# A change to a kernel

A Trainium2 kernel in raw Bass. Each change is traced through the code before it is run; then its result is given, and at the end why.

## The inputs

The reference program's inputs, by name, type and shape:

~~~text
L0_attn_x: float32 [2, 512, 512]
L0_attn_w_q: float32 [512, 512]
L0_attn_w_k: float32 [512, 512]
L0_attn_w_v: float32 [512, 512]
L0_attn_w_o: float32 [512, 512]
L0_ffn_gate_w: float32 [1376, 512]
L0_ffn_up_w: float32 [1376, 512]
L0_ffn_down_w: float32 [512, 1376]
L0_ffn_gate_scale: float32 []
L0_ffn_up_scale: float32 []
L0_ffn_down_scale: float32 []
L1_attn_in_proj_w: float32 [18560, 512]
L1_attn_conv_w: float32 [10240, 1, 4]
L1_attn_conv_b: float32 [10240]
L1_attn_dt_bias: float32 [128]
L1_attn_A_log: float32 [128]
L1_attn_D: float32 [128]
L1_attn_norm_w: float32 [8192]
L1_attn_out_w: float32 [512, 8192]
L1_ffn_lora_A: float32 [8, 16, 512]
L1_ffn_lora_B: float32 [8, 512, 16]
L1_ffn_W: float32 [512, 512]
L1_ffn_bias: float32 [512]
L1_ffn_lora_weights: float32 [8]
~~~

## The kernel

This version passes the check below. Parts that the changes do not touch are left out, as marked.

~~~python
from contextlib import ExitStack
import concourse.bass as bass
import numpy as np
from concourse import mybir
F32 = mybir.dt.float32
F32R = mybir.dt.float32r
ALU = mybir.AluOpType
ACT = mybir.ActivationFunctionType
AX = mybir.AxisListType
P = 128
B, L, D = 2, 512, 512
T = B * L
# ... lines 13 to 15 left out
NQUAD = NH // HQ * B
# ... lines 17 to 25 left out
H, HP, N, G = 128, 64, 128, 8
INTER = H * HP
CONV = INTER + 2 * G * N
CS = 128
NTOK = T // CS
NC = L // CS
HU = 8
CU = HU * HP // P
# ... lines 34 to 40 stand in the diff
V_NW = V_D + INTER // P
V_OB = V_NW + INTER // P
V_DTB = V_OB + KT
# ... lines 44 to 54 left out
def after(eng, sem, value):
    if not isinstance(value, int) or value > 0:
        eng.wait_ge(sem, value)
class Feed:
    def __init__(self, nc, ctx, name, slots, raw_slots, used, side="left", home=None):
# ... lines 60 to 64 left out
        self.hi = ctx.enter_context(nc.sbuf_tensor(f"{name}_hi", [P, slots, 512], F32R, side=side))
        self.lo = ctx.enter_context(nc.sbuf_tensor(f"{name}_lo", [P, slots, 512], F32R, side=side))
        self.arrived = [ctx.enter_context(nc.semaphore(f"{name}_arrived{s}")) for s in range(raw_slots)]
        self.hi_done = ctx.enter_context(nc.semaphore(f"{name}_hi_done"))
        self.lo_done = ctx.enter_context(nc.semaphore(f"{name}_lo_done"))
# ... lines 70 to 84 left out
    def split_hi(self, act, base, n, rounds, scale=None):
# ... lines 86 to 88 left out
        if scale is None:
            i = act.activation(self.hi[:, n % self.slots, :], src, ACT.Copy)
        else:
            i = act.activation(self.hi[:, n % self.slots, :], src, ACT.Copy, scale=scale)
# ... lines 93 to 107 left out
def emit_constants(nc, ctx, c):
# ... lines 109 to 111 left out
    with nc.Block() as block:
        @block.gpsimd
        def _(pool):
            pool.memset(c.ident[:], 0.0).then_inc(ready, 1)
            pool.memset(c.ones[:], 1.0).then_inc(ready, 1)
# ... lines 117 to 130 left out
def emit_first_norm(nc, c, x_load, x, xhi, xlo, feed, ps):
    with ExitStack() as ctx:
        sem = lambda n: ctx.enter_context(nc.semaphore(f"ln0_{n}"))
        stats_done, var_done, std_done, rstd_done, normed, turned, hi_done, lo_done = map(
            sem, "stats_done var_done std_done rstd_done normed turned hi_done lo_done".split())
# ... lines 136 to 149 left out
        def _(pe):
            for t in range(NTOK):
                pe.wait_ge(normed, t + 1)
                after(pe, lo_done, t - slots + 1)
                for k in range(KT):
                    mm = pe.transpose(ps[:, t % slots, k, :], x[:, t, k * P:(k + 1) * P], c.ident[:])
                mm.then_inc(turned, 1)
        @block.scalar
        def _(act):
            for t in range(NTOK + 2):
                if t < NTOK:
                    act.wait_ge(var_done, t + 1)
                    act.activation(rs[:, t:t + 1], mv[:, t, 1:2], ACT.Sqrt, bias=c.eps[:, 0:1]
                                   ).then_inc(std_done, 1)
                if t >= 2:
                    act.wait_ge(turned, t - 1)
                    act.activation(xhi[:, :, tokens(t - 2)], ps[:, (t - 2) % slots, :, :], ACT.Copy
# ... lines 167 to 169 left out
        def _(dve):
            def moments(t):
# ... lines 172 to 174 left out
                dve.bn_aggr(mv[:, t, :], stats[:, t, :]).then_inc(var_done, 1)
# ... lines 176 to 181 left out
            def low(t):
                dve.wait_ge(hi_done, t + 1)
                dve.tensor_tensor(xlo[:, :, tokens(t)], ps[:, t % slots, :, :],
                                  xhi[:, :, tokens(t)].bitcast(F32), ALU.subtract).then_inc(lo_done, 1)
            for t in range(NTOK + 2):
# ... lines 187 to 190 left out
                if t >= 2:
                    low(t - 2)
# ... lines 193 to 195 left out
class Stacks:
    def __init__(self, nc, ctx):
# ... lines 198 to 202 left out
        self.qs = sb("qs", [P, NB, HQ // 2, L], F32R)
        self.ks = sb("ks", [P, NB, HQ // 2, L], F32R)
        self.vs = sb("vs", [P, 2, NC, HQ, 32])
# ... lines 206 to 211 left out
    def stack(self, sp, c, it, i):
# ... lines 213 to 215 left out
        for row, dst, side, part in ((0, self.qs, 0, 0), (1, self.qs, 0, 0), (2, self.qs, 0, 1),
                                     (0, self.ks, 1, 0), (1, self.ks, 1, 1), (2, self.ks, 1, 0)):
            for half in range(2):
                src = c.qk_rows[part, side, bass.ds(r + half * 2 * DK, 2 * DK), i % 2 * L:(i % 2 + 1) * L]
# ... lines 220 to 222 left out
    def row_step(self, pe, rows, it, i, u, deep):
# ... lines 224 to 228 left out
        for half in range(2):
            at = slice(half * HALF, half * HALF + KSTACK)
            mm = pe.matmul(rows[:, u % deep, half, :], self.qs[at, i, u // 4, qt * P:(qt + 1) * P],
                           self.ks[at, i, u // 4, :], start=True, stop=True)
        mm.then_inc(self.row_sum, 1)
# ... lines 234 to 247 left out
def emit_qkv(nc, c, w, xhi, xlo, st, feed, tile_done):
    with ExitStack() as ctx:
# ... lines 250 to 255 left out
        ps = ctx.enter_context(nc.psum_tensor("qkv_ps", [P, 3, B, L], F32))
        pv = ctx.enter_context(nc.psum_tensor("qkv_pv", [P, 2, 512], F32))
# ... lines 258 to 287 left out
        def _(pe):
            for n in range(nqk):
# ... lines 290 to 293 left out
                for b in range(B):
                    for k in range(KT):
                        mm = product(pe, ps[:, n % 3, b, :], feed.hi[:, s, k * P:(k + 1) * P],
                                     feed.lo[:, s, k * P:(k + 1) * P], xhi[:, k, b * L:(b + 1) * L],
                                     xlo[:, k, b * L:(b + 1) * L], k == 0, k == KT - 1)
                mm.then_inc(tile_done, 1)
            for t in range(NTOK):
                if t >= 2:
                    pe.wait_ge(v_out, t - 1)
                for k in range(KT):
# ... lines 304 to 306 left out
                    mm = product(pe, pv[:, t % 2, :], xhi[:, k, t * P:(t + 1) * P],
                                 xlo[:, k, t * P:(t + 1) * P], feed.hi[:, s, :], feed.lo[:, s, :],
                                 k == 0, k == KT - 1)
                mm.then_inc(v_sum, 1)
# ... lines 311 to 315 left out
        def _(act):
            def hi(n):
                act.wait_ge(tile_done, n + 1)
                after(act, parts_out[n % NR], n // NR * 32)
                act.activation(qk_hi[:, n % NR, :], ps[:, n % 3, :, :].rearrange("p b t -> p (b t)"),
                               ACT.Copy, scale=scale[n]).then_inc(qk_h, 1)
# ... lines 322 to 326 left out
            for t in range(NTOK):
                act.wait_ge(v_sum, t + 1)
                act.activation(v[:, t, :], pv[:, t % 2, :], ACT.Copy).then_inc(v_out, 1)
# ... lines 330 to 345 left out
def emit_attention(nc, c, w, xhi, xlo, st, h, feed, tile_done, out_moved):
    with ExitStack() as ctx:
# ... lines 348 to 361 left out
        rows = ctx.enter_context(nc.psum_tensor("att_rows", [P, 1, 2, L], F32))
        keys = ctx.enter_context(nc.psum_tensor("att_keys", [P, 2, L], F32))
        pvs = ctx.enter_context(nc.psum_tensor("att_pv", [P, L], F32))
        ptr = ctx.enter_context(nc.psum_tensor("att_tr", [P, 512], F32))
        gu = ctx.enter_context(nc.psum_tensor("att_gu", [P, B, L], F32))
# ... lines 367 to 371 left out
        def products(kk, last):
# ... lines 373 to 445 left out
        def _(pe):
            def turn(it, i):
# ... lines 448 to 460 left out
            def pv(it, i, kt):
# ... lines 462 to 466 left out
                for j in range(HQ):
                    mm = pe.matmul(pvs[32 * j:32 * j + 32, :], vs[:, i % 2, kt, j, :],
                                   pt[:, kt % 2, j, :], start=(kt == 0), stop=(kt == NC - 1))
                mm.then_inc(pv_step, 1)
            def gate_up(it, m):
# ... lines 472 to 479 left out
                mm = pe.matmul(gu[:, b, :], wlo if p == 0 else whi, alo if p == 1 else ahi,
                               start=(k == 0 and p == 0), stop=(k == KT - 1 and p == 2))
                if k == KT - 1 and p == 2:
                    mm.then_inc(half_done if b == 0 else tile_done, 1)
# ... lines 484 to 504 left out
        def _(dve):
            def low(it, i):
                n = it * NB + i
                dve.wait_ge(neg_hi, n + 1)
                if not isinstance(it, int) or it > 0 or i >= 2:
                    dve.wait_ge(max_in[(i + 2) % NB], (it + (0 if i < 2 else 1)) * 4 * 16)
                dve.tensor_tensor(nml[:, i % 2, :], ptr[0:HQ * 4, 0:P], nmh[:, i % 2, :].bitcast(F32),
                                  ALU.subtract).then_inc(neg_lo, 1)
            def out(it, i):
                n = it * NB + i
                dve.wait_ge(pv_step, n * NC + NC)
# ... lines 516 to 559 left out
        def _(act):
            def high(it, i):
# ... lines 562 to 565 left out
                act.activation(nmh[:, i % 2, :], ptr[0:HQ * 4, 0:P], ACT.Copy).then_inc(neg_hi, 1)
# ... lines 567 to 572 left out
            def gate(it, nn, b):
                n = tile(it, nn)
                act.wait_ge(half_done if b == 0 else tile_done, n + 1)
                dst = h[:, bass.ds(it * PER + nn // 2, 1), b * L:(b + 1) * L].rearrange("p j t -> p (j t)")
# ... lines 577 to 597 left out
def emit_down(nc, c, w, xhi, xlo, h, feed, tile_done, att_moved, dt_feed, ssm_feed):
    with ExitStack() as ctx:
        sem = lambda n: ctx.enter_context(nc.semaphore(f"down_{n}"))
        (h_hi_done, h_lo_done, recip, normed, a_hi_done, a_lo_done, o_hi_done, x_in, summed, added,
         stats_done, var_done, std_done, rstd_done, scaled, turned, hi_done, lo_done, x_turned, x_copied) = map(
            sem, ("h_hi_done h_lo_done recip normed a_hi_done a_lo_done o_hi_done x_in summed added "
                  "stats_done var_done std_done rstd_done scaled turned hi_done lo_done x_turned x_copied").split())
# ... lines 605 to 614 left out
        x1 = h[:, 0:4, :].rearrange("p j t -> p (j t)").rearrange("p (n d) -> p n d", n=NTOK)
# ... lines 616 to 618 left out
        ps = ctx.enter_context(nc.psum_tensor("down_ps", [P, NTOK, D], F32))
# ... lines 620 to 625 left out
        def _(sp):
# ... lines 627 to 646 left out
            sp.dma_start(x1, c.x_rows.rearrange("(n p) d -> p n d", p=P)).then_inc(x_in, 16)
# ... lines 648 to 653 left out
        def _(pe):
            for k in range(FT):
# ... lines 656 to 659 left out
                for t in range(NTOK):
                    mm = product(pe, ps[:, t, :], h_hi[:, k % 2, tokens(t)], h_lo[:, k % 2, tokens(t)],
                                 feed.hi[:, q, :], feed.lo[:, q, :], k == 0, False)
                mm.then_inc(tile_done, 1)
            def turn_norm(t):
                pe.wait_ge(scaled, t + 1)
                for k in range(KT):
                    mm = pe.transpose(turned_tile(t)[:, k, :], xn[:, t % 2, k * P:(k + 1) * P], c.ident[:])
                mm.then_inc(turned, 1)
            def turn_sum(t):
                pe.wait_ge(lo_done, t + 1)
                for k in range(KT):
                    mm = pe.transpose(turned_tile(t)[:, k, :], x1[:, t, k * P:(k + 1) * P], c.ident[:])
                mm.then_inc(x_turned, 1)
            for t in range(NTOK):
                for k in range(KT):
# ... lines 676 to 678 left out
                    mm = product(pe, ps[:, t, :], a_hi[:, k, tokens(t)], a_lo[:, k, tokens(t)],
                                 o_hi[:, k, :], o_lo[:, k, :], False, k == KT - 1)
                mm.then_inc(summed, 1)
# ... lines 682 to 689 left out
        def _(act):
            def h_high(k):
                after(act, tile_done, FIRST + k - 1 if k >= 2 else 0)
                act.activation(h_hi[:, k % 2, :], h[:, k, :], ACT.Copy).then_inc(h_hi_done, 1)
            def a_high(k):
                act.wait_ge(normed, k + 1)
                act.activation(a_hi[:, k, :], parts(k)[:, 0, :], ACT.Copy).then_inc(a_hi_done, 1)
            def o_high(k):
                n = OUT + k
                act.wait_ge(feed.arrived[n % feed.raw_slots], (n // feed.raw_slots + 1) * 16)
                act.activation(o_hi[:, k, :], feed.raw[:, n % feed.raw_slots, :], ACT.Copy).then_inc(o_hi_done, 1)
            h_high(0)
            for k in range(FT):
# ... lines 703 to 706 left out
                elif k + 2 < FT + KT:
# ... lines 708 to 714 left out
            for t in range(NTOK + 2):
                if 1 <= t <= NTOK:
                    act.wait_ge(turned, t)
                    act.activation(xhi[:, :, tokens(t - 1)], turned_tile(t - 1), ACT.Copy).then_inc(hi_done, 1)
                if t < NTOK:
                    act.wait_ge(var_done, t + 1)
                    act.activation(rs[:, t:t + 1], mv[:, t, 1:2], ACT.Sqrt, bias=c.eps[:, 0:1]
                                   ).then_inc(std_done, 1)
                if t >= 2:
                    act.wait_ge(x_turned, t - 1)
                    after(act, x_out[t % 2], (t - 2) // 2 * 16)
                    act.activation(xt[:, t % 2, :, :], turned_tile(t - 2), ACT.Copy).then_inc(x_copied, 1)
        @block.vector
        def _(dve):
# ... lines 729 to 756 left out
            def add(t):
                if t == 0:
                    dve.wait_ge(x_in, 16)
                dve.wait_ge(summed, t + 1)
                dve.tensor_tensor(x1[:, t, :], x1[:, t, :], ps[:, t, :], ALU.add).then_inc(added, 1)
                dve.wait_ge(added, t + 1)
                dve.bn_stats(stats[:, t, :], x1[:, t, :]).then_inc(stats_done, 1)
                dve.wait_ge(stats_done, t + 1)
                dve.bn_aggr(mv[:, t, :], stats[:, t, :]).then_inc(var_done, 1)
            def scale(t):
# ... lines 767 to 770 left out
                dve.tensor_scalar(xn[:, t % 2, :], x1[:, t, :], mv[:, t, 0:1], rs[:, t:t + 1],
                                  ALU.subtract, ALU.mult).then_inc(scaled, 1)
            def low(t):
                dve.wait_ge(hi_done, t + 1)
                dve.tensor_tensor(xlo[:, :, tokens(t)], turned_tile(t), xhi[:, :, tokens(t)].bitcast(F32),
                                  ALU.subtract).then_inc(lo_done, 1)
            for t in range(NTOK):
                add(t)
                if t >= 1:
                    low(t - 1)
                scale(t)
            low(NTOK - 1)
# ... lines 783 to 793 left out
def emit_ssm(nc, c, w, xhi, xlo, feed, tile_done, dt_feed, dt_tile):
    with ExitStack() as ctx:
        sem = lambda n: ctx.enter_context(nc.semaphore(f"ssm_{n}"))
        (tap_done, taps, conv_done, x_done, gate_done, turned, xp_done, xw_done,
         seg_done, exp_done, cecl_done, st_done, y_done, states_done, decayed,
         state_done, t2_done, g_done, sq_done, sqa_done, sqs_done, cb_sum, cb_done,
         bt_turned, bt_done, c_copied, var_sum, var_done, var_out) = map(
            sem, (
# ... lines 802 to 804 left out
                "bt_turned bt_done c_copied var_sum var_done var_out").split())
# ... lines 806 to 831 left out
        sqs = sb("sqs", [P, 2, T])
# ... lines 833 to 841 left out
        pp = ctx.enter_context(nc.psum_tensor("ssm_pp", [P, 2, B, L], F32))
        p_y = ctx.enter_context(nc.psum_tensor("ssm_py", [P, 2, CU, CS], F32))
        p_state = ctx.enter_context(nc.psum_tensor("ssm_pstate", [P, CU * P], F32))
        p_turn = ctx.enter_context(nc.psum_tensor("ssm_turn", [P, CU * P], F32))
        block = ctx.enter_context(nc.Block())
        NS = 2 * NTOK
        NDE = 2 * B * (NC - 2)
        NCA = 2 * B * (NC - 1)
        NE = len(ENTRIES)
        NCV = sum(e[0] in "xBC" for e in ENTRIES)
        NG = 2 * CU
# ... lines 853 to 862 stand in the diff
        is_tile = lambda e: is_conv(e) or is_gate(e)
        def place(g, e):
            return (g, e) if e < NE else (g + 1, e - NE)
        def rank(e, test):
            return sum(test(i) for i in range(e))
        def real(g, e, ahead=0):
            g, e = place(g, e)
            r = rank(e, is_tile) + ahead
            return (g, r) if r < GT else (g + 1, r - GT)
        def exists(r, last):
            return not (last and isinstance(r[0], int) and r[0] >= G) or r[1] < NPRE
# ... lines 874 to 877 left out
        def conv_col(g, e):
            k, i = kind(e), int(ENTRIES[e][1:]) if kind(e) == "x" else 0
            ct = g * (2 * CU) + i if k == "x" else g + (INTER // P + "BC".index(k) * G)
            return ct * 5 + V_CONV
        def col(at, n=1):
            return c.vec[:, bass.ds(at, n)]
        def tile_dst(e):
            if kind(e) in "BC":
                return bc[:, "BC".index(kind(e)), :]
            i = int(ENTRIES[e][1:])
            return (xc if kind(e) == "x" else gt)[:, i // CU, i % CU, :]
        def unit_of(e):
            return int(ENTRIES[e][1:]) // CU
        def dt_bank(i):
            return (p_y[:, 0, :, :], p_state[:].rearrange("p (k t) -> p k t", k=NC), p_y[:, 1, :, :],
                    p_turn[:].rearrange("p (k t) -> p k t", k=NC))[i % 4]
        def slot(e):
            return pp[:, e % 2, :, :].rearrange("p b t -> p (b t)")
        def before(g, s, d):
            if s >= d:
                return g, s - d
            return None if isinstance(g, int) and g == 0 else (g - 1, s - d + NS)
# ... lines 900 to 903 left out
        def carry(s):
            return s // NC * (NC - 1) + max(s % NC - 1, 0)
        def carried(s):
# ... lines 907 to 913 stand in the diff
        def passes(eng, body):
            body(0, False)
            with eng.Fori(1, G - 1) as g:
# ... lines 917 to 919 left out
        def _(sp):
# ... lines 921 to 924 left out
            def sums(g, s):
                arrays = 2 if s % NC > 0 else 1
                after(sp, st_done, g * NS + (s - 1))
                src = c.cum_dram[s % NTOK, 0:arrays, bass.ds(g * (2 * HU) + s // NTOK * HU, HU), :]
                sp.dma_start(cumb[:, s % 2, 0:arrays, :, :], src.partition_broadcast(P)).then_inc(cum_in[s % 2], 16)
            def parameters(g, unit):
                src = c.par_dram[bass.ds(g * 2 + unit, 1)]
                sp.dma_start(gpar[:, unit, :, :, :], src.rearrange("u p a n h -> p (u a) n h")
                             ).then_inc(gpar_in[unit], 16)
                src = c.dec_dram[bass.ds(g * (2 * HU) + unit * HU, HU)]
                sp.dma_start(cdec[:, unit, :, :], src.partition_broadcast(P)
                             ).then_inc(dec_in[unit], 16)
            def out(g, s):
                sp.wait_ge(g_done, g * NS + (s + 1))
                t = s % NTOK
# ... lines 940 to 947 stand in the diff
                if e == 6:
                    sp.wait_ge(dt_dve, 5 + NTOK)
                    sp.dma_start(c.cum_dram[:, 0].rearrange("n h t -> h n t"), cum).then_inc(cum_out, 16)
# ... lines 951 to 965 left out
            def body(g, last):
                for s in range(NS):
                    for e in AT[s]:
                        r = real(g, e, AHEAD + 2)
                        if is_tile(e) and exists(r, last):
                            weight(r)
                    if behind(g, s, 2, last):
# ... lines 973 to 979 stand in the diff
                    if last and 0 <= s - NTOK - 1 < NPRE:
                        i = s - NTOK - 1
                        sp.wait_ge(pre_done, i + 1)
                        sp.dma_start(c.pre_dram[i], pre_dst(i)).then_inc(pre_out, 16)
                    if s == NTOK + 1 and not last:
# ... lines 985 to 991 stand in the diff
                    if last and s == 15:
                        sp.wait_ge(rms_inv, 1)
                        sp.dma_start(over_partitions(c.rs_dram[0:G - 1]), rms[:, 0, :]).then_inc(rms_out, 16)
# ... lines 995 to 1000 left out
            squares_out(G - 1, 1)
            for q in g_out:
# ... lines 1003 to 1009 stand in the diff
                pg, po = (g, e - 2) if e >= 2 else (g - 1, e - 2 + NE)
                if isinstance(pg, int) and pg < 0:
                    return
                if isinstance(pg, int) and pg == G:
# ... lines 1014 to 1017 left out
                elif is_gate(po):
                    pe.wait_ge(gate_done, pg * NG + (rank(po, is_gate) + 1))
                else:
                    pe.wait_ge(cb_done if ENTRIES[po] == "products" else bt_done, pg + 1)
            def entry(g, e):
                g, e = place(g, e)
                slot_free(g, e)
                if is_tile(e):
                    r = rank(e, is_tile)
                    pe.wait_ge(feed.lo_done, g * GT + (r + 1))
                    q = r % feed.slots
                    for b in range(B):
                        for k in range(KT):
                            mm = product(pe, pp[:, e % 2, b, :], feed.hi[:, q, k * P:(k + 1) * P],
                                         feed.lo[:, q, k * P:(k + 1) * P], xhi[:, k, b * L:(b + 1) * L],
                                         xlo[:, k, b * L:(b + 1) * L], k == 0, k == KT - 1)
                    mm.then_inc(tile_done, 1)
                    return
                dst = pp[:, e % 2, :, :].rearrange("p b (c t) -> p (b c) t", c=NC)
                if ENTRIES[e] == "products":
                    pe.wait_ge(x_done, g * NCV + 2)
                    for t in range(NTOK):
                        mm = pe.matmul(dst[:, t, :], bc[:, 0, t * CS:(t + 1) * CS],
                                       bc[:, 1, t * CS:(t + 1) * CS], start=True, stop=True)
                    mm.then_inc(cb_sum, 1)
                else:
                    for t in range(NTOK):
                        mm = pe.transpose(dst[:, t, :], bc[:, 0, t * CS:(t + 1) * CS], c.ident[:])
                    mm.then_inc(bt_turned, 1)
            def turn(g, s):
# ... lines 1048 to 1051 left out
                after(pe, xp_done, g * NS + s)
                t = s % NTOK
                for ct in range(CU):
# ... lines 1055 to 1063 stand in the diff
                unit = 1 if s < NTOK else 0
                summed = s >= NTOK or before(g, 0, 1) is not None
                if ch < NC - 1:
                    pe.wait_ge(xw_done, g * NCA + (carried(s) + 1))
# ... lines 1068 to 1081 stand in the diff
                if ch > 0:
                    pe.wait_ge(state_done, g * NCA + carried(s))
                    pe.wait_ge(cecl_done, g * NCA + (carry(s) + 1))
                for ct in range(CU):
                    if ch > 0:
                        for r in range(2):
                            h = 2 * ct + r
                            pe.matmul(p_y[r * HP:(r + 1) * HP, s % 2, ct, :],
                                      state[:, ch % 2, h * HP:(h + 1) * HP], cecl[:, s % 2, h, :],
                                      start=True, stop=False)
                    for r in range(2):
                        h = 2 * ct + r
                        mm = pe.matmul(p_y[r * HP:(r + 1) * HP, s % 2, ct, :], xp[:, s % 2, h * HP:(h + 1) * HP],
                                       sct[:, s % 2, h, :], start=(ch == 0), stop=True)
                mm.then_inc(y_done, 1)
            pe.wait_ge(dt_feed.lo_done, 1)
            for b in range(B):
                for k in range(KT):
                    mm = product(pe, pp[:, 1, b, :], dt_feed.hi[:, 0, k * P:(k + 1) * P],
                                 dt_feed.lo[:, 0, k * P:(k + 1) * P], xhi[:, k, b * L:(b + 1) * L],
                                 xlo[:, k, b * L:(b + 1) * L], k == 0, k == KT - 1)
            mm.then_inc(dt_tile, 1)
            for e in range(FIRST):
# ... lines 1105 to 1107 left out
                if e == DT_TURN:
                    pe.wait_ge(dt_dve, 5 + NTOK)
                    pe.wait_ge(dt_act, 4 + NTOK)
                    for i in range(6):
# ... lines 1112 to 1114 left out
                        for q in range(NC):
                            t = i % 2 * NC + q
                            mm = pe.transpose(dt_bank(i)[:, q, :], src[:, t * CS:(t + 1) * CS], c.ident[:])
                        mm.then_inc(dt_turned, 1)
            pe.wait_ge(dt_copied, 6)
            turn(0, 0)
            def body(g, last):
                for s in range(NS):
                    entries = [e for e in AT[s] if made(e, last)]
                    for e in entries[:1]:
                        entry(g, e)
                    if behind(g, s, 1, last):
                        turn(*behind(g, s, 1, last))
                    scan(g, s)
                    for e in entries[1:]:
# ... lines 1130 to 1139 stand in the diff
                gg, rr = r
                feed.split_hi(act, gg * GT, rr, gg * (GT // feed.raw_slots) + rr // feed.raw_slots)
            def first_tap(g, e):
                g, e = place(g, e)
                act.wait_ge(tile_done, g * GT + (rank(e, is_tile) + 1))
                if kind(e) in "BC":
                    after(act, bt_turned, g)
                    if kind(e) == "C":
# ... lines 1148 to 1150 left out
                act.activation(tile_dst(e), slot(e), ACT.Copy, scale=col(conv_col(g, e) + 3)
                               ).then_inc(tap_done, 1)
            def copy_pre(i):
# ... lines 1154 to 1156 left out
                act.activation(pre_dst(i), slot(i), ACT.Copy).then_inc(pre_done, 1)
            def silu(g, e):
# ... lines 1159 to 1163 left out
                else:
                    act.wait_ge(tile_done, g * GT + (rank(e, is_tile) + 1))
                    after(act, g_done, g * NS - (NTOK if unit_of(e) == 0 else 0))
                    act.activation(tile_dst(e), slot(e), ACT.Silu).then_inc(gate_done, 1)
            def copy_b_c(g):
                act.wait_ge(bt_turned, g + 1)
                after(act, states_done, g * NCA)
                e = ENTRIES.index("turn B")
                act.activation(btok[:].rearrange("p c n -> p (c n)"), slot(e), ACT.Copy).then_inc(bt_done, 1)
                act.wait_ge(x_done, g * NCV + 2)
                after(act, cecl_done, g * NCA)
                act.activation(cc[:], bc[:, 1, :], ACT.Copy).then_inc(c_copied, 1)
            def lags(g, s):
                n, unit = g * NS + s, s // NTOK
                if s % NTOK == 0:
                    act.wait_ge(gpar_in[unit], g * 16 + 16)
                act.wait_ge(cum_in[s % 2], g * (NS // 2 * 16) + (s // 2 + 1) * 16)
                after(act, y_done, n - 1)
                for h in range(HU):
                    i = act.activation(sct[:, s % 2, h, :], cumb[:, s % 2, 0, h, :], ACT.Relu, scale=-1.0,
                                       bias=gpar[:, unit, 0, s % NTOK, h:h + 1])
                i.then_inc(seg_done, 1)
            def decays(g, s):
                act.wait_ge(seg_done, g * NS + (s + 1))
                act.activation(sct[:, s % 2, :, :], sct[:, s % 2, :, :], ACT.Exp, scale=-1.0).then_inc(exp_done, 1)
            def square(g, s):
# ... lines 1190 to 1198 stand in the diff
            act.wait_ge(dt_act, 2)
            act.activation(dt, e_, ACT.Exp, scale=-1.0).then_inc(dt_act, 1)
            act.wait_ge(dt_act, 3)
            act.activation(da, dt, ACT.Ln, bias=c.ones[:, 0:1]).then_inc(dt_act, 1)
            for e in range(FIRST):
# ... lines 1204 to 1209 left out
                if is_tile(e):
                    if rank(e, is_tile) + AHEAD >= feed.begun:
                        high((0, rank(e, is_tile) + AHEAD))
# ... lines 1213 to 1220 left out
            def body(g, last):
                for s in range(NS):
                    if s == 0:
                        copy_b_c(g)
                    for e in AT[s - 1][-1:] if s else ():
                        if last and e >= NE and made(e, last):
                            copy_pre(e - NE)
# ... lines 1228 to 1238 stand in the diff
                    tiles = [r for r in (real(g, e, AHEAD) for e in AT[s] if is_tile(e)) if exists(r, last)]
                    for r in tiles[:1]:
                        high(r)
                    if behind(g, s, 1, last):
                        lags(*behind(g, s, 1, last))
                    if before(g, s, 2):
                        square(*before(g, s, 2))
# ... lines 1246 to 1251 left out
                    if s in SILU_END and (SILU_END[s] < NE or not last):
                        silu(g, SILU_END[s])
                    elif s in SILU_END and made(SILU_END[s], last):
                        copy_pre(SILU_END[s] - NE)
# ... lines 1256 to 1266 stand in the diff
                g, e = place(g, e)
                k = g * NCV + rank(e, is_conv)
                dve.wait_ge(tap_done, k + 1)
                dst = tile_dst(e).rearrange("p (b t) -> p b t", b=B)
                for tap in (2, 1, 0):
# ... lines 1272 to 1274 left out
                    i = dve.scalar_tensor_tensor(dst[:, :, sh:L], pp[:, e % 2, :, 0:L - sh],
                                                 col(conv_col(g, e) + tap), dst[:, :, sh:L],
# ... lines 1277 to 1280 left out
            def mask(g):
                dve.wait_ge(cb_sum, g + 1)
                after(dve, st_done, g * NS)
                e = ENTRIES.index("products")
                dve.tensor_tensor(cbm[:], slot(e).rearrange("p (c t) -> p c t", c=NTOK),
                                  c.causal[:].unsqueeze(1).broadcast_to([P, NTOK, CS]), ALU.mult
                                  ).then_inc(cb_done, 1)
            def heads(a, s):
                return gpar[:, s // NTOK, a, s % NTOK, :].unsqueeze(2).broadcast_to([P, HU, HP])
            def grown(g, s):
                if s % NC > 0:
# ... lines 1292 to 1316 left out
            def advance(g, s):
                ch = s % NC
                if ch < NC - 1:
                    dve.wait_ge(states_done, g * NCA + (carried(s) + 1))
                    new = state[:, (ch + 1) % 2, :]
                    if ch == 0:
                        after(dve, y_done, g * NS + s)
                        i = dve.tensor_copy(new, p_state[:])
                    else:
                        dve.wait_ge(decayed, g * NDE + (decays_before(s) + 1))
                        i = dve.tensor_tensor(new, new, p_state[:], ALU.add)
# ... lines 1328 to 1339 left out
            for e in range(FIRST):
                if e == DT_SUM:
# ... lines 1342 to 1349 left out
                    for t in range(NTOK):
                        dve.tensor_tensor_scan(cum[:, t, :], c.ones[:], da[:, t * CS:(t + 1) * CS], 0.0,
# ... lines 1352 to 1354 left out
                if e == DT_TURN:
                    for i in range(6):
                        dve.wait_ge(dt_turned, i + 1)
                        for q in range(NC):
                            mv = dve.tensor_copy(par[:, :, i // 2, i % 2 * NC + q, :],
                                                 dt_bank(i)[:, q, :].rearrange("p (u h) -> p u h", h=HU))
                        mv.then_inc(dt_copied, 1)
            mask(0)
            scaled(0, 0)
            def body(g, last):
                for s in range(NS):
                    if before(g, s, 1):
                        advance(*before(g, s, 1))
                    grown(g, s)
                    scores(g, s)
                    if before(g, s, 1):
                        finish(*before(g, s, 1))
                    if last and s == 12:
                        dve.wait_ge(rms_in, 32)
                        dve.memset(rms_eps[:], RMS_EPS)
                        dve.tensor_tensor(rms[:, 0, :], rms[:, 0, :], rms[:, 1, :], ALU.add).then_inc(rms_sum, 1)
# ... lines 1376 to 1388 stand in the diff
        def _(pool):
            def heads(a, s):
                return gpar[:, s // NTOK, a, s % NTOK, :].unsqueeze(2).broadcast_to([P, HU, HP])
            def by_head(x):
                return x.rearrange("p (h d) -> p h d", h=HU)
            def weigh(g, s):
                n = g * NS + s
                if s % NC < NC - 1:
# ... lines 1397 to 1400 left out
            def decay(g, s):
                ch = s % NC
                if 0 < ch < NC - 1:
# ... lines 1404 to 1407 left out
                    pool.tensor_tensor(by_head(state[:, (ch + 1) % 2, :]), by_head(state[:, ch % 2, :]),
# ... lines 1409 to 1419 left out
                                   gt[:, s // NTOK, :, t * CS:(t + 1) * CS], ALU.mult).then_inc(g_done, 1)
            def add_squares(g, s):
                n, t = g * NS + s, s % NTOK
# ... lines 1423 to 1429 stand in the diff
            def low(r):
                gg, rr = r
                feed.split_lo(pool, gg * GT, rr)
            for r in range(feed.begun, rank(FIRST, is_tile) + AHEAD):
                low((0, r))
            weigh(0, 0)
            def body(g, last):
                for s in range(NS):
                    for e in AT[s - 1] if s else ():
# ... lines 1439 to 1444 stand in the diff
                    if before(g, s, 2):
                        add_squares(*before(g, s, 2))
                    if behind(g, s, 1, last):
# ... lines 1448 to 1452 left out
def emit_out(nc, c, w, xhi, xlo, x_out):
    with ExitStack() as ctx:
# ... lines 1455 to 1475 left out
        ps = ctx.enter_context(nc.psum_tensor("out_ps", [P, KT, T], F32))
# ... lines 1477 to 1492 left out
        def _(sp):
# ... lines 1494 to 1506 left out
            for unit in range(2):
                sp.dma_start(halves[:, unit, :], over_partitions(c.var_dram[unit, G - 1:G])).then_inc(sq_in, 16)
            def body(g, last):
                first = isinstance(g, int) and not last
# ... lines 1511 to 1531 left out
        def _(pe):
            def spread(base, n, hi, lo, start, stop):
                pe.wait_ge(feed.lo_done, base + (n + 1))
                q = n % feed.slots
                for b in range(B):
                    for o in range(KT):
                        mm = product(pe, ps[:, o, b * L:(b + 1) * L], feed.hi[:, q, o * P:(o + 1) * P],
                                     feed.lo[:, q, o * P:(o + 1) * P], hi[:, b * L:(b + 1) * L],
                                     lo[:, b * L:(b + 1) * L], start, stop)
                mm.then_inc(tile_done, 1)
# ... lines 1542 to 1550 left out
        def _(act):
            def norm_w(g, j):
                return c.vec[:, bass.ds(g * NB + (V_NW + j), 1)]
# ... lines 1554 to 1556 left out
            def g_high(g, j):
                g, j = (g, j) if j < NB else (g + 1, j - NB)
                act.wait_ge(scaled, g * NB + (j + 1))
                after(act, tile_done, g * NB + (PRE + j - NQ + 1) if not isinstance(g, int) or g * NB + j >= NQ else 0)
                act.activation(g_hi[:, j % NQ, :], gs[:, j % NQ, :], ACT.Copy).then_inc(g_hi_done, 1)
            act.wait_ge(h_in, 16)
            act.activation(h_hi[:], h[:], ACT.Copy).then_inc(h_hi_done, 1)
# ... lines 1564 to 1576 left out
        def _(dve):
            def low(g, n):
                scale = (c.vec[:, bass.ds(g * NB + (V_NW + n - PRE), 1)] if n >= PRE else
                         lc[:, 0:1] if n == PRE - 1 else None)
                feed.split_lo(dve, g * NB, n, scale)
            def scale_g(g, j):
# ... lines 1583 to 1586 left out
                dve.tensor_tensor(gs[:, j % NQ, :], graw[:, j % NR, :],
                                  rs[:, bass.ds(g, 1), :].rearrange("p g t -> p (g t)"), ALU.mult
# ... lines 1589 to 1598 left out
            low(0, 0)
# ... lines 1600 to 1603 left out
            def body(g, last):
                for j in range(NB):
                    if j == 2 and isinstance(g, int) and not last:
                        dve.wait_ge(std, 1)
                        dve.reciprocal(sums[:], sums[:]).then_inc(rstd, 1)
                    if j == NB - 2 and isinstance(g, int) and not last:
# ... lines 1610 to 1619 left out
                    low(g, PRE + j)
# ... lines 1621 to 1628 left out
def build(nc, w, vec, x_rows, x_out, upto=99):
# ... lines 1630 to 1641 left out
    c.var_dram = scratch("squares", (2, G, T))
    c.rs_dram = scratch("rstd", (G, T))
    with ExitStack() as ctx:
        sb = lambda cx, n, s, d=F32, side="left": cx.enter_context(nc.sbuf_tensor(n, s, d, side=side))
        c.ident, c.ones = sb(ctx, "ident", [P, P]), sb(ctx, "ones", [P, P])
# ... lines 1647 to 1651 left out
        with ExitStack() as cs:
# ... lines 1653 to 1655 left out
            with ExitStack() as cx:
# ... lines 1657 to 1660 left out
                with ExitStack() as cy:
                    st = Stacks(nc, cy)
                    with ExitStack() as cz:
# ... lines 1664 to 1666 left out
                        with ExitStack() as ca:
                            ps = ca.enter_context(nc.psum_tensor("ln0_ps", [P, 4, KT, CS], F32))
# ... lines 1669 to 1681 left out
def layout(i):
# ... lines 1683 to 1695 left out
    parts = {"B": (zb, 1), "C": (zc, 1), "x": (zx, 2 * CU), "g": (zg, 2 * CU)}
    groups = []
    for g in range(G):
        for e in ENTRIES:
# ... lines 1700 to 1730 left out
~~~

## The check

Each version is built for the chip and then run in the instruction-level simulator with its race detector on. The run must end, and the outputs must be finite and agree with the reference within bounds. A version can fail by a data race, a semaphore race, a deadlock, NaN or inf, wrong values, a read of memory that it has not written, or a refusal by the build. The simulator fills memory that was never written with NaN and refuses most reads of bytes that still belong to an earlier tile.

## Change 1, to the kernel above

~~~diff
--- before.py
+++ after.py
@@ -34,7 +34,7 @@
 LN_EPS = 1e-5
 RMS_EPS = 1e-5
 GS = INTER // G
-ENTRIES = ["B", "C", "g0", "x0", "x1", "g1", "g2", "x2", "x3", "g3", "products", "turn B",
+ENTRIES = ["B", "C", "g0", "g1", "x0", "x1", "x2", "x3", "g2", "g3", "products", "turn B",
            "x4", "x5", "g4", "g5", "x6", "g6", "x7", "g7"]
 V_CONV = 0
 V_D = V_CONV + CONV // P * 5
@@ -853,10 +853,10 @@
         FIRST = ENTRIES.index("turn B") + 1
         DT_SUM, DT_EXP, DT_TURN = 1, 3, 5
         AHEAD = 2
-        AT = [(12,), (13,), (14, 15), (16,), (17,), (18,), (19,), (20,), (21,), (22, 23), (24,),
-              (25, 26), (27,), (28,), (29, 30), (31,)]
-        SILU_START = {3: (15, 12, 13), 5: (17, 16), 7: (19, 18), 10: (20, 21), 12: (26, 23, 24), 15: (27, 28)}
-        SILU_END = {2: 14, 9: 22, 11: 25, 14: 29}
+        AT = [(12,), (13,), (14,), (15, 16), (17,), (18,), (19,), (20,), (21,), (22,), (23, 24),
+              (25,), (26,), (27,), (28,), (29, 30, 31)]
+        SILU_START = {3: (14, 12, 13), 5: (17, 16), 7: (19, 18), 10: (22, 20, 21), 13: (24, 25), 15: (28, 26, 27)}
+        SILU_END = {3: 15, 10: 23, 15: 29}
         kind = lambda e: ENTRIES[e % NE][0]
         is_conv = lambda e: kind(e) in "xBC"
         is_gate = lambda e: kind(e) == "g"
@@ -907,7 +907,7 @@
             s = max(s, 0)
             return s // NC * (NC - 1) + s % NC
         def var_before(g, s):
-            return g * 4 + (s // NC - 2) if s >= NTOK or not isinstance(g, int) or g > 0 else 0
+            return g * 2 + s // NTOK
         def decays_before(s):
             s = max(s, 0)
             return s // NC * (NC - 2) + min(max(s % NC - 1, 0), NC - 2)
@@ -940,8 +940,10 @@
                 sp.dma_start(c.g_dram[bass.ds(g * (2 * CU) + s // NTOK * CU, CU), :, t * CS:(t + 1) * CS]
                              .rearrange("k p t -> p k t"), go[:, s % 2, :, :]).then_inc(g_out[s % 2], 16)
             def squares_out(g, unit):
-                sp.wait_ge(var_done, g * 4 + (unit * 2 + 2))
-                sp.dma_start(c.var_dram[unit, bass.ds(g, 1), :], sqs[0:1, unit, :]).then_inc(var_out, 16)
+                sp.wait_ge(var_done, g * 2 + (unit + 1))
+                for b in range(B):
+                    sp.dma_start(c.var_dram[unit, bass.ds(g, 1), b * L:(b + 1) * L],
+                                 sqs[32 * b:32 * b + 1, unit, 0:L]).then_inc(var_out, 16)
             for e in range(rank(FIRST, is_tile) + AHEAD + 2):
                 if e >= feed.begun:
                     weight((0, e))
@@ -973,7 +975,7 @@
                         sums(*behind(g, s, 2, last))
                     if s == 1 and before(g, 0, 1):
                         squares_out(g - 1, 0)
-                    if s == 9 and before(g, 0, 1):
+                    if s == 5 and before(g, 0, 1):
                         squares_out(g - 1, 1)
                     if before(g, s, 1):
                         out(*before(g, s, 1))
@@ -985,7 +987,7 @@
                         sp.wait_ge(y_done, g * NS + NTOK)
                         parameters(g + 1, 0)
                     if last and s == 10:
-                        sp.wait_ge(var_out, 2 * (G - 1) * 16)
+                        sp.wait_ge(var_out, 2 * (G - 1) * B * 16)
                         for unit in range(2):
                             sp.dma_start(rms[:, unit, :], over_partitions(c.var_dram[unit, 0:G - 1])
                                          ).then_inc(rms_in, 16)
@@ -1003,7 +1005,7 @@
                 sp.wait_ge(q, G * NS // 2 * 16)
             sp.wait_ge(rms_out, 16)
             sp.wait_ge(pre_out, NPRE * 16)
-            sp.wait_ge(var_out, 2 * G * 16)
+            sp.wait_ge(var_out, 2 * G * B * 16)
         @block.tensor
         def _(pe):
             def slot_free(g, e):
@@ -1055,9 +1057,10 @@
                     mm = pe.transpose(p_turn[:, ct * P:(ct + 1) * P],
                                       xc[:, s // NTOK, ct, t * CS:(t + 1) * CS], c.ident[:])
                 mm.then_inc(turned, 1)
-            def squares(b, unit):
-                mm = pe.matmul(p_state[0:32, :], c.ones[:, 0:32], sqs[:, unit, b * L:(b + 1) * L],
-                               start=True, stop=True)
+            def squares(unit):
+                for b in range(B):
+                    mm = pe.matmul(p_state[32 * b:32 * b + 32, :], c.ones[:, 0:32], sqs[:, unit, b * L:(b + 1) * L],
+                                   start=True, stop=True)
                 mm.then_inc(var_sum, 1)
             def scan(g, s):
                 t, ch = s % NTOK, s % NC
@@ -1068,14 +1071,14 @@
                     after(pe, state_done, g * NCA + carried(s))
                     if s == 0:
                         pe.wait_ge(bt_done, g + 1)
-                    if ch == 0 and (summed or s == NTOK):
+                    if s % NTOK == NC and summed:
                         after(pe, var_done, var_before(g, s))
                     pe.matmul(p_state[:], btok[:, t, :], xw[:, s % 2, :], start=True, stop=True
                               ).then_inc(states_done, 1)
-                elif summed:
+                elif summed and s % NTOK < NC:
                     pe.wait_ge(state_done, g * NCA + carried(s))
                     pe.wait_ge(sqs_done, g * NS + (0 if s < NTOK else NTOK))
-                    squares(s % NTOK // NC, unit)
+                    squares(unit)
                 pe.wait_ge(xp_done, g * NS + (s + 1))
                 pe.wait_ge(st_done, g * NS + (s + 1))
                 after(pe, t2_done, g * NS + (s - 1))
@@ -1130,10 +1133,8 @@
                         entry(g, e)
             passes(pe, body)
             pe.wait_ge(sqs_done, G * NS)
-            pe.wait_ge(var_done, G * 4 - 2)
-            squares(0, 1)
-            pe.wait_ge(var_done, G * 4 - 1)
-            squares(1, 1)
+            pe.wait_ge(var_done, G * 2 - 1)
+            squares(1)
         @block.scalar
         def _(act):
             def high(r):
@@ -1190,9 +1191,9 @@
                 act.wait_ge(g_done, g * NS + (s + 1))
                 after(act, sqs_done, g * NS + s)
                 act.activation(sq[:], go[:, s % 2, :, :], ACT.Square).then_inc(sq_done, 1)
-            def copy_squares(k, unit, b):
-                act.wait_ge(var_sum, k * 2 + (b + 1))
-                act.activation(sqs[0:1, unit, b * L:(b + 1) * L], p_state[0:1, :], ACT.Copy).then_inc(var_done, 1)
+            def copy_squares(k, unit):
+                act.wait_ge(var_sum, k + 1)
+                act.activation(sqs[0:32 * B, unit, 0:L], p_state[0:32 * B, :], ACT.Copy).then_inc(var_done, 1)
             act.activation(na[:], c.vec[:, V_ALOG:V_ALOG + 1], ACT.Exp).then_inc(dt_act, 1)
             act.wait_ge(dt_dve, 1)
             act.activation(e_, z, ACT.Abs).then_inc(dt_act, 1)
@@ -1228,11 +1229,7 @@
                         elif is_conv(e) and made(e, last):
                             first_tap(g, e)
                     if s % NC == 0 and s % NTOK > 0 and (s > NTOK or before(g, 0, 1)):
-                        copy_squares(g * 2 - 1 + s // NTOK, 1 - s // NTOK, 0)
-                    if s == NTOK and before(g, 0, 1):
-                        copy_squares(g * 2 - 1, 1, 1)
-                    if s == 0 and before(g, 0, 1):
-                        copy_squares(g * 2 - 2, 0, 1)
+                        copy_squares(g * 2 - 1 + s // NTOK, 1 - s // NTOK)
                     for e in SILU_START.get(s, ()):
                         if e < NE or not last:
                             silu(g, e)
@@ -1256,11 +1253,9 @@
                     for r in tiles[1:]:
                         high(r)
             passes(act, body)
-            copy_squares(2 * G - 2, 0, 1)
             square(G - 1, NS - 2)
             square(G - 1, NS - 1)
-            copy_squares(2 * G - 1, 1, 0)
-            copy_squares(2 * G - 1, 1, 1)
+            copy_squares(2 * G - 1, 1)
         @block.vector
         def _(dve):
             def conv(g, e):
@@ -1376,13 +1371,13 @@
                     if last and s == 14:
                         dve.wait_ge(rms_std, 1)
                         dve.reciprocal(rms[:, 0, :], rms[:, 0, :]).then_inc(rms_inv, 1)
-                    if s == NS - 1 and not last:
-                        mask(g + 1)
                     for e in AT[s - 1][-1:] if s else ():
                         if is_conv(e) and (e < NE or not last):
                             conv(g, e)
                     if behind(g, s, 1, last):
                         scaled(*behind(g, s, 1, last))
+                    if s == NS - 1 and not last:
+                        mask(g + 1)
             passes(dve, body)
             finish(G - 1, NS - 1)
         @block.gpsimd
@@ -1423,7 +1418,7 @@
                 pool.wait_ge(sq_done, n + 1)
                 pool.tensor_tensor(sq[:, 0:2, :], sq[:, 0:2, :], sq[:, 2:4, :], ALU.add).then_inc(sqa_done, 1)
                 if t == 0:
-                    after(pool, var_out, g * 32 - (16 if s == 0 else 0))
+                    after(pool, var_out, g * 64 - (32 if s == 0 else 0))
                 pool.wait_ge(sqa_done, n + 1)
                 pool.tensor_tensor(sqs[:, s // NTOK, t * CS:(t + 1) * CS], sq[:, 0, :], sq[:, 1, :], ALU.add
                                    ).then_inc(sqs_done, 1)
@@ -1439,6 +1434,9 @@
                         r = real(g, e, AHEAD)
                         if is_tile(e) and exists(r, last):
                             low(r)
+                    for e in AT[NS - 1] if s == 0 and before(g, 0, 1) else ():
+                        if is_tile(e):
+                            low(real(g - 1, e, AHEAD))
                     decay(g, s)
                     if before(g, s, 1):
                         output(*before(g, s, 1))
~~~

### Trace

1. Hunks in order.
- `ENTRIES`: reordered to 0 B, 1 C, 2 g0, 3 g1, 4 to 7 x0 to x3, 8 g2, 9 g3, 10 products, 11 turn B; 12 to 19 unchanged.
- `AT`, `SILU_START`, `SILU_END`: new schedule of `pp` slots; s=15 now holds (29, 30, 31).
- `var_before`: `g * 2 + s // NTOK`, a `var_done` count.
- `squares_out`: one wait, two DMAs from `sqs` rows 0 and 32, +32 on `var_out`.
- SP: unit 1 sent at s=5; `var_out` constants times B.
- PE: `squares(unit)` does both batches into `p_state` partitions 0:32 and 32:64; run only at s%8=3; tail changed.
- ACT: `copy_squares(k, unit)` copies 64 partitions, at s=4 and s=12 and the tail.
- DVE: `mask(g + 1)` moved after `conv` and `scaled`.
- Pool: `var_out` waits doubled; extra `low` at s=0 for `AT[15]`.

2. Do the AT entries cover a group? 12 to 31 each appear once, 20 in all. The last member of each tuple, if it is a convolution, gets `first_tap`/`conv` at s+1. The non-last members are 15 (g5), 23 (g1), 29 (g3), 30 (products): no convolution among them, and `SILU_END` has 15 at 3, 23 at 10, 29 at 15.

3. Do counts match issue order? Gates by rank: 14, 15, 17, 19, 22, 23, 28, 29. ACT order is s3 14, end of s3 15, s5 17, s7 19, s10 22, end 23, s15 28, end 29: equal. Convolutions by rank: 12, 13, 16, 18, 20, 21, 24, 25, 26, 27. ACT silus: s3 12, 13; s5 16; s7 18; s10 20, 21; s13 24, 25; s15 26, 27: equal, each after its `conv` on DVE (27 at s14).

4. Can `slot_free` (entry e waits on e-2) block PE for ever?
- 16 after scan(3) needs 14, ACT start of s3. 17 at s4 needs 15, end of s3.
- 18 at s5 needs conv(16), DVE s4. 19 at s6 needs 17, ACT s5. 20 needs conv(18), s6. 21 at s8 needs 19, s7.
- 22 needs conv(20) at s8, 23 needs conv(21) at s9, 24 after scan(10) needs silu(22) at the start of s10. 25 needs 23, end of s10. 26, 27, 28 need conv 24, 25, 26 at s11, s12, s13.
- s15: 29 needs conv(27), s14. 30 after scan(15) needs silu(28), start of s15. 31 needs silu(29), end of s15, which needs the tile of 29, first on PE in s15, and `g_done` at (g+1)*16-8, long met. ACT's `lags(g+1, 0)` before it needs `y_done` 16g+15, scan(14).
No cycle in the printed lines.

5. Does the moved `mask` close a cycle? PE in s15 issues entry 29, turn(g+1, 0), scan(15), entry 30. DVE in s15 runs scores(15), finish(14), scaled(g+1, 0), mask. scan(15) needs `st_done` 16g+16 and `xp_done` 16g+16, both issued earlier on DVE. `scaled` needs the turn, which precedes scan(15) and needs `x_done` from the silus of s15. `mask` then waits `cb_sum` from entry 30. The next scores(g+1, 0) follows mask. The WAR on `cbm` is closed by `after(dve, st_done, g * NS)`.

6. Weights. Pool lowers `AT[s-1]` at s, so the tile of 29 would be lost without the new loop. `real(g-1, 29, 2)`: place gives (g, 9), rank 9, plus 2 is (g, 11). The neighbour at s15 lowered e=28, rank 8+2=10; at s1 e=12 gives 12. The order 10, 11, 12 holds. In group 0 the prologue lowers up to 11 and `before(0, 0, 1)` is None. PE needs tile 11 at s1 for entry 13. ACT's `high` of 11 is in s15 of the previous pass. In the last pass `(G-1, 11)` exists, and (G, 11) is wanted only if NPRE passes 11, which the printed `s - NTOK - 1 < NPRE` rules suggest it does not.

7. Pre tiles of the last pass: 20 copied at s8, 21 s9, 22 s10 by `AT[9][-1:]`, 23 at the end of s10, 24 s11. SP asks for pre i at s=9+i. Order kept, and entry 24 after scan(10) finds pre 2 copied. `NPRE` and `pre_dst` are left out.

8. Squares, timing. s=11, g=0: `elif summed and s % NTOK < NC` is met; waits are `state_done` carried(11)=9, the read of `p_state` by advance(10), and `sqs_done` 8. Then two matmuls. At s=12 PE waits `var_done` 0*2+1=1; ACT copies with k=0, waiting `var_sum` 1. At g=1, s=3: `sqs_done` 16, the second `var_sum`; ACT s=4 has k=2*1-1=1, waits 2; PE scan(4) waits `var_before`=2. SP: unit 0 waits 2g+1, unit 1 2g+2. All agree. ACT reaches the copy at s4 after `first_tap(16)`, whose tile PE issues after scan(3), before scan(4): no deadlock.

9. Squares, operands. Output quadrants 0:32 and 32:64 of one bank, 512 fp32 columns, both `start=True`. The Trainium skill on PSUM says a first matmul clears bits over the bank in the quadrants written, so the second does not disturb the first; in any case nothing accumulates. Column start partitions 0 and 32 are legal. ACT reads 64 partitions, all written, and writes `sqs[0:64, unit, 0:512]` only after `var_sum`, carried by the last matmul; the TensorE page gives matmuls completing in program order. Rows 0 and 32 hold batches 0 and 1, and the DMA takes `32 * b`, destination `b*L`: values right.

10. Is reuse of `sqs` ordered? Pool at s=0 of g waits 64g-32, i.e. unit 0 of g-1; at s=8 64g. Could unit 1's increments meet the first wait early, since DMA completion is not FIFO? Those DMAs need `var_done` 2g from ACT s4, and ACT s3 runs `square(g, 1)`, which waits `sqs_done` 16g+1, so pool's wait has already passed. Likewise ACT s11 `square(g, 9)` waits 16g+9, before the copy at s12. So every `var_out` wait equals all that can be in flight. Last pass at s10: 2*7*2*16=448=64*7, with unit 1 of G-2 sent at s5. The end total is 512.

11. Tail. With the s=15 squares gone, who orders `squares(1)` after DVE's read of `p_state` in advance(14)? scan(15) still has `if ch > 0: pe.wait_ge(state_done, ...)` with carried(15)=12, which includes it. `var_done` 2G-1 orders unit 0's copy, and ACT's final copy has k=2G-1, waiting 2G.

12. Prologue: PE's loop waits by kind, so it adapts. ACT's lines 1204 to 1209 and 1213 to 1220, DVE's conv lines and the homes of `dt`, `da`, `e_`, `z` are left out; g1 is now written at 3 rather than 5, near `DT_TURN` = 5. A clash there cannot be shown from the printed lines.

13. Weighing: no fault follows from the printed code. The riskiest new access is the 64-partition ACT write over `sqs`, still an operand of the matmuls; it is closed by `act.wait_ge(var_sum, k + 1)`, and its reuse by `after(pool, var_out, g * 64 - ...)`. The remaining doubt is the unseen prologue and `pre_dst`. A pass is the forecast.

Verdict before the run: it passes the check (chance of passing: 83 in 100).

### Result

The version passed the check. It also gave the right result on a Trainium2 chip.

## Why change 1 passed

A near version deadlocked:

~~~text
DeadlockException: Deadlock detected!
simulate(): machine quiescent with 42 timeline(s) still parked — deadlock:
  core 0 I-10099: parked on SemWait { wait: SyncWait { sync_type: semaphore, id: 242, ant_name: Some("ssm_cum_in1"), wait_mode: sem_ge_reg, wait_value: None, wait_reg: Some("Activation_tmp_10095") }, receive_overhead_ns: 4 }
  core 0 I-11596: parked on SemWait { wait: SyncWait { sync_type: semaphore, id: 204, ant_name: Some("ssm_turned"), wait_mode: sem_ge_reg, wait_value: None, wait_reg: Some("DVE_tmp_11593") }, receive_overhead_ns: 11 }
[cut]
~~~

From that version to this one:

~~~diff
--- before.py
+++ after.py
@@ -1435,4 +1435,7 @@
                         if is_tile(e) and exists(r, last):
                             low(r)
+                    for e in AT[NS - 1] if s == 0 and before(g, 0, 1) else ():
+                        if is_tile(e):
+                            low(real(g - 1, e, AHEAD))
                     decay(g, s)
                     if before(g, s, 1):
~~~

`g3` is entry 9, and so 29 one group ahead, in both orders; moving 29 from the tuple of s=14 to that of s=15 puts a tile in the last tuple, `(29, 30, 31)`. Pool lowers tiles from `AT[s - 1] if s else ()`, so `AT[15]` is never visited. In the old schedule it held only `(31,)`, "turn B", which needs no weight.

`real(g - 1, 29, AHEAD)` is (g, 11): entry 9 of group g, rank 9, plus 2. PE needs that tile at s=1 for entry 13, through `pe.wait_ge(feed.lo_done, g * GT + (r + 1))`, which is 30 for g=1. The prologue covers tile 11 of group 0 only. The added loop over `AT[NS - 1]` at s=0 lowers it between tile 10 (s=15 of the previous pass) and tile 12 (s=1).

Without these lines each later group is one low half short, and the near version went quiescent. Its message shows DVE on `ssm_turned`, which PE increments, and an Activation wait on `ssm_cum_in1`, which SP's DMA fills; both compare with a register, so they fit the looped passes. Likely PE is parked behind the missing tile and the others behind PE. The printed part of the message does not show PE's wait, and `split_lo` is left out, so the exact wait that closes it is not pinned. The rule comes from the code: each tile needs one `low`, in rank order.

The trace in hindsight. The forecast was right. Step 6 decided it: it says the tile of 29 "would be lost without the new loop" and gives the order 10, 11, 12. Recounting gives the same: e=28 gives 8+2=10, e=29 gives 9+2=11, e=12 gives 10+2=12. Steps 6 and 7 leaned on the left-out `NPRE` and `pre_dst`, and step 12 on the unseen prologue. The pass settles those doubts for the simulator, and the right result on the chip agrees. Steps 8 to 11 recount correctly: `carried(11)` is 9, `carried(15)` is 12, and `var_out` reaches 448 and then 512.

To carry over. When a software-pipelined schedule table is reordered, check every consumer that reads it one step late and skips the wrap at s=0: an item moved into the last slot needs its own handling in the next pass.
